# Filler matmuls added to the TensorE stream at the start of the kernel, before the first image turns, and between the steps of the last wave

A Trainium2 kernel in raw Bass, reviewed for correctness before it was run.

## The reference

~~~python
import numpy as np
import jax
import jax.numpy as jnp
def _softmax(x, axis=-1):
    return jax.nn.softmax(x, axis=axis)
def _gelu(x):
    return jax.nn.gelu(x, approximate=True)
def _silu(x):
    return jax.nn.silu(x)
def _sigmoid(x):
    return jax.nn.sigmoid(x)
def _layernorm(x, axis=-1, eps=1e-05):
    m = jnp.mean(x, axis=axis, keepdims=True)
    v = jnp.var(x, axis=axis, keepdims=True)
    return (x - m) / jnp.sqrt(v + eps)
def _scatter_add(tgt, idx, src, axis=0):
    return tgt.at[idx].add(src)
def _segment_sum(src, seg, n):
    return jax.ops.segment_sum(src, seg, n)
kernel_name = 'mk_metaformer_d1_conv_nhwc128_r4_91893a'
def setup_inputs(seed: int=0):
    np.random.seed(seed)
    _w = jnp.asarray
    def _rec_inputs():
        import jax
        import jax.numpy as jnp
        _gk = jax.random.key(seed)
        x = -7.109e-05 + 0.9999 * jax.random.normal(jax.random.fold_in(_gk, 1), (32, 32, 32, 32), jnp.float32)
        return x
    x = _rec_inputs()
    def _L0_conv_setup():
        import jax, jax.numpy as jnp
        import numpy as np
        B, H, W, C = (32, 32, 32, 32)
        key = jax.random.key(seed)
        k1, k2 = jax.random.split(key)
        x = jax.random.normal(k1, (B, H, W, C), dtype=jnp.float32)
        W_sel = jax.random.normal(k2, (C, 4), dtype=jnp.float32) * 0.05
        b_sel = jnp.zeros((4,), dtype=jnp.float32)
        return {'x': x, 'W_sel': W_sel, 'b_sel': b_sel}
    _L0_conv_all = _L0_conv_setup()
    _L0_conv_in = {k: v for k, v in _L0_conv_all.items() if k in ('W_sel', 'b_sel')}
    del _L0_conv_all
    def _L0_ffn_setup():
        import jax, jax.numpy as jnp
        import numpy as np
        B, S, D, E, H, O, K = (128, 512, 32, 16, 128, 32, 8)
        key = jax.random.key(seed)
        k0, k1, k2, k3 = jax.random.split(key, 4)
        x = jax.random.normal(k0, (B, S, D), dtype=jnp.float32)
        gate_w = jax.random.normal(k1, (E, D), dtype=jnp.float32) * (1.0 / np.sqrt(D))
        gate_b = jnp.zeros((E,), dtype=jnp.float32)
        weight1 = jax.random.uniform(k2, (E, D + 1, H), dtype=jnp.float32, minval=-1.0, maxval=1.0) * (1.0 / np.sqrt(D + 1))
        weight2 = jax.random.uniform(k3, (E, H + 1, O), dtype=jnp.float32, minval=-1.0, maxval=1.0) * (1.0 / np.sqrt(H + 1))
        return {'x': x, 'gate_w': gate_w, 'gate_b': gate_b, 'weight1': weight1, 'weight2': weight2}
    _L0_ffn_all = _L0_ffn_setup()
    _L0_ffn_in = {k: v for k, v in _L0_ffn_all.items() if k in ('gate_w', 'gate_b', 'weight1', 'weight2')}
    del _L0_ffn_all
    return {'x': x, 'L0_conv_W_sel': _L0_conv_in['W_sel'], 'L0_conv_b_sel': _L0_conv_in['b_sel'], 'L0_ffn_gate_w': _L0_ffn_in['gate_w'], 'L0_ffn_gate_b': _L0_ffn_in['gate_b'], 'L0_ffn_weight1': _L0_ffn_in['weight1'], 'L0_ffn_weight2': _L0_ffn_in['weight2']}
def reference(x, L0_conv_W_sel, L0_conv_b_sel, L0_ffn_gate_w, L0_ffn_gate_b, L0_ffn_weight1, L0_ffn_weight2):
    import jax
    import jax.numpy as jnp
    def _L0_conv_ref(x, W_sel, b_sel):
        import jax, jax.numpy as jnp
        import numpy as np
        B, H, W, C = (32, 32, 32, 32)
        pooled = jnp.mean(x, axis=(1, 2))
        weights = jax.nn.softmax(pooled @ W_sel + b_sel, axis=-1)
        out = jnp.zeros_like(x)
        for i in range(4):
            rot = jnp.rot90(x, k=i, axes=(1, 2))
            out = out + rot * weights[:, i, None, None, None]
        return out
    def _L0_ffn_ref(x, gate_w, gate_b, weight1, weight2):
        import jax, jax.numpy as jnp
        import numpy as np
        B, S, D, E, H, O, K = (128, 512, 32, 16, 128, 32, 8)
        Bn, Sn, Dn = x.shape
        logits = jnp.einsum('bsd,ed->bse', x, gate_w) + gate_b
        probs = jax.nn.softmax(logits, axis=1)
        vals, idx = jax.lax.top_k(probs.transpose(0, 2, 1), K)
        topv = vals.transpose(0, 2, 1)
        topi = idx.transpose(0, 2, 1)
        flat_idx = topi.reshape(Bn, K * E)
        gathered = jnp.take_along_axis(x, flat_idx[:, :, None], axis=1)
        gathered = gathered.reshape(Bn, K, E, Dn)
        pooled = jnp.einsum('bked,bke->bed', gathered, topv)
        ones = jnp.ones((E, Bn, 1), dtype=x.dtype)
        h = jnp.concatenate([pooled.transpose(1, 0, 2), ones], axis=-1)
        h = jax.nn.gelu(jnp.einsum('ebd,edh->ebh', h, weight1), approximate=False)
        h = jnp.concatenate([h, ones], axis=-1)
        out = jnp.einsum('ebh,eho->ebo', h, weight2)
        out = out.transpose(1, 0, 2)
        weighted = jnp.einsum('beo,bke->bkeo', out, topv).reshape(Bn, K * E, O)
        outputs = jnp.zeros((Bn, Sn, O), dtype=x.dtype)
        outputs = outputs.at[jnp.arange(Bn)[:, None], flat_idx].add(weighted)
        return outputs
    def _gn(v, G=32, eps=1e-05):
        B_, H_, W_, C_ = v.shape
        g = v.reshape(B_, H_, W_, G, C_ // G)
        m = jnp.mean(g, axis=(1, 2, 4), keepdims=True)
        s = jnp.var(g, axis=(1, 2, 4), keepdims=True)
        return ((g - m) / jnp.sqrt(s + eps)).reshape(v.shape)
    def _ln_c(v, eps=1e-06):
        m = jnp.mean(v, axis=-1, keepdims=True)
        s = jnp.var(v, axis=-1, keepdims=True)
        return (v - m) / jnp.sqrt(s + eps)
    def _ln_t(v, eps=1e-05):
        m = jnp.mean(v, axis=-1, keepdims=True)
        s = jnp.var(v, axis=-1, keepdims=True)
        return (v - m) / jnp.sqrt(s + eps)
    def _to_tokens(v):
        B_, H_, W_, C_ = v.shape
        return v.reshape(B_, H_ * W_, C_)
    def _from_tokens(t, like):
        return t.reshape(like.shape)
    x = x + _L0_conv_ref(_ln_c(x), L0_conv_W_sel, L0_conv_b_sel)
    t = _to_tokens(x)
    t = t + _L0_ffn_ref(_ln_t(t), L0_ffn_gate_w, L0_ffn_gate_b, L0_ffn_weight1, L0_ffn_weight2)
    x = _from_tokens(t, x)
    return x
_drawn_inputs = setup_inputs
def setup_inputs(seed=0):
    import zlib
    import numpy as np
    out = dict(_drawn_inputs(seed))
    spreads = {'L0_conv_b_sel': (0.0, 0.1), 'L0_ffn_gate_b': (0.0, 0.1)}
    factors = {'L0_conv_W_sel': 8.0, 'L0_ffn_gate_w': 8.0, 'L0_ffn_weight1': 8.0, 'L0_ffn_weight2': 8.0}
    for name, (base, spread) in spreads.items():
        noise = np.random.default_rng([zlib.crc32(name.encode()), seed]).standard_normal(out[name].shape)
        drawn = base * np.exp(spread * noise) if base else spread * noise
        out[name] = jnp.asarray(drawn.astype(out[name].dtype))
    for name, factor in factors.items():
        out[name] = (out[name] * factor).astype(out[name].dtype)
    return out
~~~

## The kernel before

This version passed the check below.

Parts that the change does not touch are left out, as marked.

~~~python
from contextlib import ExitStack
import concourse.bass as bass
from concourse import mybir
ALU = mybir.AluOpType
ACT = mybir.ActivationFunctionType
AX = mybir.AxisListType
F32 = mybir.dt.float32
P = 128
BANK = 512
TOPK = 8
ROTS = 4
EPS_IN = 1e-6
EPS_TOK = 1e-5
class Links:
    def __init__(self, eng, sem, per):
        self.eng, self.sem, self.per = eng, sem, per
    def begin(self, n):
        self.base, self.i = n * self.per, 0
    def then(self, ins):
        self.i += 1
        ins.then_inc(self.sem, 1)
        self.eng.wait_ge(self.sem, self.base + self.i)
# ... lines 23 to 37 left out
):
    B, HH, WW, C = x.shape
    E, _, H = weight1.shape
    O = weight2.shape[2]
    S = HH * WW
    Q = HH // 2
    T = 2
    K = Q // T
    HB = B // 2
    GB = 4
    NG = B // GB
    HG = HB // GB
    NP = NG // 2
    PB = 2 * GB
    NC = 4
    CK = K // NC
    NCH = 2 * NC
    RB = P // C
    WIN = 2 * ROTS - 1
    assert (HH, WW, C, E, H, O, K) == (32, 32, 32, 16, 128, 32, 8) and PB * E == P
    WAVES = [(0, 2), (2, 4)]
    with ExitStack() as ctx:
        def sb(name, shape):
            return ctx.enter_context(nc.sbuf_tensor(name, shape, F32))
        def sem(name):
            return ctx.enter_context(nc.semaphore(name))
        psum = ctx.enter_context(nc.psum_tensor("psum", [P, 8, BANK], F32))
        CONV, TURN, ROWS, STAT, WORK = 0, 2, 4, 6, 7
        HID, OUTS, BACK = (CONV + 1, TURN), (CONV, TURN + 1), (CONV + 1, WORK)
        SHIFT_AT, WEIGHT_AT, SSUM1_AT, NEWTON_AT, SSUM2_AT, VAR2_AT, GATEB_AT, PARITY_AT, RDEN_AT = (
            0, 64, 192, 256, 320, 384, 448, 450, 464)
        LOGIT_AT, SLOTS_AT = 128, 64
        ident = sb("ident", [P, P])
        same_image = sb("same_image", [P, P])
        centre = sb("centre", [P, P])
        own_slot = sb("own_slot", [P, PB, O])
        tile_of = sb("tile_of", [P, T, Q])
        same_tile = sb("same_tile", [P, ROTS, T, Q])
# ... lines 76 to 136 left out
        slot_out = sb("slot_out", [O, B, E])
        spread = sb("spread", [P, NP, PB, O])
        x_loaded = [sem(f"x_chunk_{c}_loaded") for c in range(NCH)]
        first_loaded = [sem(f"first_quadrant_{i}_loaded") for i in range(4)]
        c_loaded = sem("constants_loaded")
        w_loaded = sem("expert_weights_loaded")
        mask_link = sem("mask_link")
        masks = sem("masks_made")
        fills = sem("fills_made")
        setup_link = sem("setup_link")
# ... lines 147 to 235 left out
        N_MOVES = (ROTS - 1) * T * CK
# ... lines 237 to 252 left out
        EVERY, EVEN, ODD = slice(None), slice(0, None, 2), slice(1, None, 2)
        N_POOL_STORES = (NC * N_MOVES + 2 * T) // 2
        N_STORES = 2 * (NC * N_MOVES + 2 * T) - N_POOL_STORES
# ... lines 256 to 264 left out
        LAST = NP - 1
        TURNS = [("t", 0), ("t", 1), ("t", 2), ("t", 3), ("take", 0), ("take", 1),
# ... lines 267 to 269 left out
        SUMS = [(q, i) for w in range(2) for i in range(NC) for q in range(*WAVES[w])]
        N_FIRST = len(SUMS) // 2
        def sum_bank(n):
            return CONV + n % 2 if n < N_FIRST else (ROWS, ROWS + 1, CONV, CONV + 1)[n % 4]
        def bank_free(n):
            return max([m + 1 for m in range(n) if sum_bank(m) == sum_bank(n)], default=0)
        N_CONST = 16 * 5
        N_GATE_TABLES = ROTS + 2
        @block.sync
        def _(sp):
            def constants():
# ... lines 281 to 286 left out
                sp.dma_start(gateb[:],
                             gate_b.rearrange("(a e c) -> a e c", a=1, c=1).broadcast_to([PB, E, 1])
                             ).then_inc(c_loaded, 16)
            def expert_weights():
# ... lines 291 to 319 left out
        def _(pool):
            def make_masks():
                link = Links(pool, mask_link, 7)
                link.begin(0)
                link.then(pool.memset(ident[:], 0.0))
                link.then(pool.memset(same_image[:], 1.0))
                link.then(pool.memset(own_slot[:], 1.0))
                v = same_image[:].rearrange("p (b c) -> p b c", c=C)
                link.then(pool.affine_select(out=v, in_=v, compare_op=ALU.is_ge, fill=0.0, base=0,
                                             pattern=[[-C, GB], [0, C]], channel_multiplier=1))
                link.then(pool.affine_select(out=ident[:], in_=ident[:], compare_op=ALU.not_equal, fill=1.0,
                                             base=0, pattern=[[-1, P]], channel_multiplier=1))
                link.then(pool.affine_select(out=v, in_=v, compare_op=ALU.is_ge, fill=0.0, base=C - 1,
                                             pattern=[[C, GB], [0, C]], channel_multiplier=-1))
                link.then(pool.affine_select(out=own_slot[:], in_=own_slot[:], compare_op=ALU.is_ge, fill=0.0,
                                             base=0, pattern=[[-E, PB], [0, O]], channel_multiplier=1))
                link.end()
                pool.affine_select(out=own_slot[:], in_=own_slot[:], compare_op=ALU.is_ge, fill=0.0,
                                   base=E - 1, pattern=[[E, PB], [0, O]], channel_multiplier=-1
                                   ).then_inc(masks, 1)
            def centre_input(c):
                pool.wait_ge(sum1_ready, c + 1)
# ... lines 342 to 410 left out
        def _(act):
# ... lines 412 to 439 left out
            def keep_t(g):
                for half in range(2):
                    act.wait_ge(turned, turn_no("t", g, half) + 1)
                    reach(act, logits_done, 2 * (g - 2) + half + 1)
                    act.activation(t_chan[:, g % 2, half * BANK:half * BANK + BANK],
                                   psum[:, TURN + half], ACT.Copy).then_inc(turn_kept, 1)
            def keep_take(q):
                reach(act, gathered, q - 1)
                for half in range(2):
                    act.wait_ge(turned, turn_no("take", q, half) + 1)
                    act.activation(take_tok[:, q % 2, half * 4:half * 4 + 4].rearrange("p k r -> p (k r)"),
                                   psum[:, TURN + half], ACT.Copy).then_inc(turn_kept, 1)
            def exp_rows(q):
                act.wait_ge(neg_max_ready, q + 1)
                reach(act, picked_ready, q - 1)
                act.activation(prob[:, q % 2], psum[:, ROWS:ROWS + 2].rearrange("p s k -> p (s k)"), ACT.Exp,
                               bias=neg_max[:, q:q + 1], accum_out=den[:, q:q + 1]).then_inc(prob_ready, 1)
                act.activation(top_e[:, q], top[:, q], ACT.Exp, bias=neg_max[:, q:q + 1]
# ... lines 458 to 462 left out
            def hidden_units(w):
                lo, hi = WAVES[w]
                n = (hi - lo) * PB
                act.wait_ge(hidden_done, w + 1)
                act.activation(hidden[:, :, lo * PB:hi * PB],
                               psum[:, HID[w], 0:E * n].rearrange("p (e b) -> p e b", b=n),
                               ACT.Gelu).then_inc(hidden_ready, 1)
# ... lines 470 to 535 left out
        def _(dve):
# ... lines 537 to 540 left out
            def mask_tables():
                dve.wait_ge(masks, 1)
                link = Links(dve, setup_link, 2)
                link.begin(0)
                link.then(dve.tensor_reduce(tile_of[:].rearrange("p t h -> p (t h)"),
                                            ident[:].rearrange("p (q t) -> p t q", q=ROTS), AX.X, ALU.add))
                link.then(dve.tensor_reduce(stat(PARITY_AT, 2),
                                            own_slot[:, :, 0].rearrange("p (a b) -> p b a", b=2), AX.X, ALU.add))
                link.end()
                dve.scalar_tensor_tensor(centre[:], same_image[:], -1.0 / C, ident[:], ALU.mult, ALU.add
                                         ).then_inc(mask_tables_ready, 1)
                n = P // ROTS
# ... lines 553 to 558 left out
            def gate_tables():
# ... lines 560 to 562 left out
                scale = float(C) ** 0.5 / S
                w = psum[:, ROWS, 0:ROTS]
                link.then(dve.tensor_scalar(wsel_win[:, 0:ROTS], w[:, ::-1], scale, None, ALU.mult))
                link.then(dve.tensor_scalar(wsel_win[:, ROTS:WIN], w[:, ROTS - 1:0:-1], scale, None, ALU.mult))
# ... lines 567 to 578 left out
            def gate_rows_ready():
                dve.wait_ge(masks, 1)
                dve.wait_ge(c_loaded, N_CONST)
                link = Links(dve, gate_row_link, 3)
# ... lines 583 to 586 left out
                link.end()
                dve.tensor_tensor(gate_diag[:], own_slot[0:GB * E, 0:GB],
                                  gate_cent[:].unsqueeze(1).broadcast_to([GB * E, GB, C]), ALU.mult
                                  ).then_inc(gate_diag_ready, 1)
# ... lines 591 to 616 left out
                own = psum[:, WORK, 0:HG * (HB + GB)].rearrange("p (j k) -> p j k", j=HG)[:, :, 0:GB]
                dve.tensor_tensor(
                    wsel_rhs[:, h], own.unsqueeze(3).broadcast_to([P, HG, GB, WIN]),
                    wsel_own[:].unsqueeze(1).broadcast_to([P, HG, GB, WIN]), ALU.mult
                    ).then_inc(wsel_rhs_ready, 1)
            def turn_cells(at):
                return stat(at, HB * ROTS).rearrange("p (b k) -> p b k", k=ROTS)
            def rot_shift(h):
                dve.wait_ge(rot_logits, h + 1)
                lg = turn_cells(SHIFT_AT)
                dve.tensor_tensor(lg, psum[:, WORK, LOGIT_AT:LOGIT_AT + HB * ROTS].rearrange("p (b k) -> p b k", k=ROTS),
                                  bsel_turn[:].unsqueeze(1).broadcast_to([P, HB, ROTS]), ALU.add
                                  ).then_inc(rot_biased, 1)
                dve.wait_ge(rot_biased, h + 1)
                dve.tensor_reduce(rot_max[:, h], lg, AX.X, ALU.max).then_inc(rot_max_ready, 1)
                dve.wait_ge(rot_max_ready, h + 1)
                dve.tensor_tensor(rot_low[:, h], lg, rot_max[:, h].unsqueeze(2).broadcast_to([P, HB, ROTS]),
                                  ALU.subtract).then_inc(rot_shifted, 1)
            def rot_weights(h):
                dve.wait_ge(rot_exp_ready, h + 1)
                rden = stat(RDEN_AT, HB)
                weight_l.begin(h)
                weight_l.then(dve.tensor_reduce(rot_den[:, h], rot_exp[:, h], AX.X, ALU.add))
                weight_l.then(dve.reciprocal(rden, rot_den[:, h]))
                weight_l.end()
                dve.tensor_tensor(turn_cells(WEIGHT_AT + h * HB * ROTS), rot_exp[:, h],
                                  rden.unsqueeze(2).broadcast_to([P, HB, ROTS]), ALU.mult
                                  ).then_inc(rot_w_ready, 1)
            def mix_turns(g):
                h = g // HG
                dve.wait_ge(rot_w_ready, h + 1)
                dve.wait_ge(mask_tables_ready, 2 * ROTS + 1)
                n, m = GB * ROTS, P // ROTS
                dve.tensor_tensor(
                    mix[:, GB * g:GB * g + GB].rearrange("p b (q t) -> p b q t", q=ROTS),
                    stat(WEIGHT_AT, n, g).rearrange("p (b q) -> p b q", q=ROTS).unsqueeze(3)
                    .broadcast_to([P, GB, ROTS, m]),
                    same_tile[:].rearrange("p q t h -> p q (t h)").unsqueeze(1)
                    .broadcast_to([P, GB, ROTS, m]), ALU.mult).then_inc(mix_ready, 1)
            def add_turns(g):
                for half in range(2):
                    dve.wait_ge(conv_done, 2 * g + half + 1)
                    b = GB * g + 2 * half
                    v = xs[:, b:b + 2].rearrange("p b k c -> p (b k c)")
                    dve.tensor_tensor(v, psum[:, CONV + half], v, ALU.add).then_inc(x1_ready, 1)
            def var_tokens(g):
                n = K * GB
                v = stat(SSUM2_AT, n, g % 2).rearrange("p (s b) -> p s b", s=K)
                d = stat(VAR2_AT, n, g % 2).rearrange("p (s b) -> p s b", s=K)
                dve.wait_ge(square2_ready, g + 1)
                dve.tensor_reduce(v, square2[:, g % 2], AX.X, ALU.add).then_inc(ssum2_ready, 1)
                dve.wait_ge(ssum2_ready, g + 1)
                dve.wait_ge(msq_eps_ready, 2 * (g // HG) + 2)
                dve.scalar_tensor_tensor(d, v, 1.0 / C, group(msq_eps, g), ALU.mult, ALU.subtract
                                         ).then_inc(vraw2_ready, 1)
                dve.wait_ge(vraw2_ready, g + 1)
                dve.tensor_scalar(group(var2, g), d, EPS_TOK, None, ALU.max).then_inc(var2_ready, 1)
            def max_rows(q):
                dve.wait_ge(logits_done, 4 * q + 4)
                dve.max(top[:, q], psum[:, ROWS:ROWS + 2].rearrange("p s k -> p (s k)")).then_inc(top_ready, 1)
                dve.wait_ge(top_ready, q + 1)
                dve.scalar_tensor_tensor(neg_max[:, q:q + 1], top[:, q, 0:1], gateb[:, 0:1], stat(GATEB_AT),
                                         ALU.add, ALU.subtract, reverse1=True).then_inc(neg_max_ready, 1)
            def pick_rows(q):
                dve.wait_ge(prob_ready, 2 * q + 2)
                reach(dve, picked_ready, q)
                dve.match_replace(rest[:], top_e[:, q], prob[:, q % 2], 0.0).then_inc(rest_ready, 1)
                dve.reciprocal(rden[:, q:q + 1], den[:, q:q + 1]).then_inc(rden_ready, 1)
                dve.wait_ge(rest_ready, q + 1)
                dve.tensor_tensor(picked[:, q], prob[:, q % 2], rest[:], ALU.subtract).then_inc(picked_ready, 1)
                dve.wait_ge(rden_ready, q + 1)
                dve.tensor_scalar(par_rden[:, q], stat(PARITY_AT, 2), rden[:, q:q + 1], None, ALU.mult
                                  ).then_inc(par_ready, 1)
            def keep_slots(q):
                dve.wait_ge(gathered, q + 1)
                dve.wait_ge(par_ready, q + 1)
                dve.tensor_scalar(slot_half[:, q], psum[:, WORK, 0:C], par_rden[:, q, 0:1], None, ALU.mult
                                  ).then_inc(slot_half_ready, 1)
                dve.wait_ge(slot_half_ready, q + 1)
                dve.scalar_tensor_tensor(
                    slots[:, q], psum[:, WORK, C:2 * C].unsqueeze(1).broadcast_to([P, RB, C]),
                    par_rden[:, q, 1:2], slot_half[:, q].unsqueeze(1).broadcast_to([P, RB, C]),
                    ALU.mult, ALU.add).then_inc(slots_ready, 1)
            def keep_turned_slots(q):
                dve.wait_ge(slots_turned, q + 1)
                dve.tensor_tensor(slots_c[:, :, q * PB:q * PB + PB].rearrange("p (k r) b -> p k r b", r=RB),
                                  psum[:, WORK, SLOTS_AT:SLOTS_AT + P].rearrange("p (b k r) -> p k r b", r=RB, b=PB),
                                  same_image[:].rearrange("p (r c) -> p c r", c=C)[:, 0].unsqueeze(1)
                                  .unsqueeze(3).broadcast_to([P, E // RB, RB, PB]), ALU.mult
                                  ).then_inc(slots_c_ready, 1)
            def bias_out(w):
                lo, hi = WAVES[w]
                n = (hi - lo) * PB
                dve.wait_ge(slot_out_done, w + 1)
                dve.tensor_tensor(slot_out[:, lo * PB:hi * PB],
                                  psum[0:O, OUTS[w], 0:E * n].rearrange("p (e b) -> p b e", b=n),
                                  b2[:].unsqueeze(1).broadcast_to([O, n, E]), ALU.add
                                  ).then_inc(slot_out_ready, 1)
            def spread_out(w):
                lo, hi = WAVES[w]
                dve.wait_ge(slot_out_turned, w + 1)
                for q in range(lo, hi):
                    dve.scalar_tensor_tensor(
                        spread[:, q], psum[:, BACK[w], q * O:q * O + O].unsqueeze(1).broadcast_to([P, PB, O]),
                        rden[:, q:q + 1], own_slot[:], ALU.mult, ALU.mult).then_inc(spread_ready, 1)
            def add_slots(lo, hi):
                for n in range(lo, hi):
                    q, i = SUMS[n]
                    dve.wait_ge(scattered, n + 1)
                    v = xs_slots[:, CK * i:CK * i + CK, q * PB:q * PB + PB]
                    dve.tensor_tensor(
                        v, psum[:, sum_bank(n)].rearrange("p (s b c) -> p s b c", s=CK, c=O), v, ALU.add
                        ).then_inc(added, 1)
            dve.memset(ones[:], 1.0).then_inc(fills, 1)
            dve.memset(ceps_in[:], C * EPS_IN).then_inc(fills, 1)
            mask_tables()
            sum_input(0)
            sum_input(1)
            sum_input(2)
            ssum_input(0)
            ssum_input(1)
            sum_input(3)
            rstd_input(0)
            ssum_input(2)
            rstd_input(1)
            rstd_input(2)
            ssum_input(3)
            sum_input(4)
            rstd_input(3)
            gate_rows_ready()
            gate_tables()
            keep_gate()
            select_turns(0)
            rot_shift(0)
            rot_weights(0)
            sum_input(5)
            mix_turns(0)
            mix_turns(1)
            mix_turns(2)
            mix_turns(3)
            ssum_input(4)
            add_turns(0)
            ssum_input(5)
            var_tokens(0)
            add_turns(1)
            sum_input(6)
            rstd_input(4)
            var_tokens(1)
            add_turns(2)
            sum_input(7)
            rstd_input(5)
            add_turns(3)
            var_tokens(2)
            var_tokens(3)
            ssum_input(6)
            ssum_input(7)
            rstd_input(6)
            rstd_input(7)
            max_rows(0)
            select_turns(1)
            rot_shift(1)
            pick_rows(0)
            rot_weights(1)
            mix_turns(4)
            mix_turns(5)
            mix_turns(6)
            max_rows(1)
            add_turns(4)
            mix_turns(7)
            pick_rows(1)
            keep_slots(0)
            add_turns(5)
            keep_turned_slots(0)
            var_tokens(4)
            add_turns(6)
            var_tokens(5)
            keep_slots(1)
            add_turns(7)
            keep_turned_slots(1)
            var_tokens(6)
            var_tokens(7)
            bias_out(0)
            spread_out(0)
            max_rows(2)
            add_slots(0, 2)
            pick_rows(2)
            add_slots(2, 4)
            max_rows(3)
            add_slots(4, 6)
            pick_rows(3)
            add_slots(6, 8)
            keep_slots(2)
            keep_turned_slots(2)
            keep_slots(3)
            keep_turned_slots(3)
            bias_out(1)
            spread_out(1)
            add_slots(8, 16)
        @block.tensor
        def _(pe):
            def centre_wsel():
                pe.wait_ge(mask_tables_ready, 1)
                pe.wait_ge(c_loaded, N_CONST)
                pe.matmul(psum[:, ROWS, 0:ROTS], centre[:], wsel[:], start=True, stop=True
                          ).then_inc(wsel_centred, 1)
            def gate_turn():
                pe.wait_ge(gate_diag_ready, 1)
                pe.transpose(psum[:, CONV, 0:GB * E], gate_diag[:].rearrange("p b c -> p (b c)"),
                             ident[0:GB * E, 0:GB * E])
                pe.transpose(psum[0:O, CONV + 1, 0:E], b2_rows[:], ident[0:E, 0:E]
                             ).then_inc(gate_turned, 1)
            def pool_chunk(c):
                h, i = divmod(c, NC)
                hb = slice(HB * h, HB * h + HB)
                pe.wait_ge(rstd1_ready, c + 1)
                reach(pe, rot_biased, h)
                for s in range(CK * i, CK * i + CK):
                    pe.matmul(psum[0:HB, WORK], rstd1[:, s, hb], xs_slots[:, s, hb],
                              start=(s == 0), stop=(s == K - 1)).then_inc(pooled, 1)
            def turn_pooled(h):
                pe.wait_ge(pooled_kept, h + 1)
                pe.wait_ge(masks, 1)
                for j in range(HG):
                    mm = pe.transpose(psum[:, WORK, HB * j:HB * j + HB], pooled_rows[:, h, P * j:P * j + P],
                                      ident[0:HB, 0:HB])
                mm.then_inc(pooled_turned, 1)
            def rot_select(h):
                pe.wait_ge(wsel_rhs_ready, h + 1)
                pe.wait_ge(fills, 2)
                n = P // ROTS
                v = wsel_rhs[:, h].rearrange("p j b k -> p (j b) k")
                for q in range(ROTS):
                    mm = pe.matmul(psum[n * q:n * q + n, WORK, LOGIT_AT:LOGIT_AT + HB * ROTS], ones[:],
                                   v[:, :, 3 - q:7 - q], start=True, stop=True)
                mm.then_inc(rot_logits, 1)
            def turn_images(g):
                pe.wait_ge(mix_ready, g + 1)
                pe.wait_ge(y_ready, NC * (g // HG) + NC)
                pe.wait_ge(gate_ready, 2)
                if g == HG:
                    pe.wait_ge(w1_ready, 1)
                for half in range(2):
                    reach(pe, x1_ready, 2 * (g - 1) + half + 1)
                    for i in range(2):
                        b = GB * g + 2 * half + i
                        mm = pe.matmul(psum[:, CONV + half, i * K * C:(i + 1) * K * C], mix[:, b],
                                       ys[:, :, b], start=True, stop=True)
                    mm.then_inc(conv_done, 1)
            def turn_t(g):
                pe.wait_ge(t_ready, g + 1)
                for half in range(2):
                    reach(pe, turn_kept, turn_no("t", g, half) - 1)
                    for i in range(4):
                        mm = pe.transpose(psum[:, TURN + half, i * P:i * P + P],
                                          group(ys, g)[:, 4 * half + i].rearrange("p b c -> p (b c)"), ident[:])
                    mm.then_inc(turned, 1)
            def gate_logits(g):
                reach(pe, prob_ready, 2 * (g // 2) - 1)
                m = GB * E
                for half in range(2):
                    pe.wait_ge(turn_kept, turn_no("t", g, half) + 1)
                    pe.matmul(psum[m * (g % 2):m * (g % 2) + m, ROWS + half], gate_cols[:],
                              t_chan[:, g % 2, half * BANK:half * BANK + BANK], start=True, stop=True
                              ).then_inc(logits_done, 1)
            def turn_take(q):
                pe.wait_ge(picked_ready, q + 1)
                for half in range(2):
                    reach(pe, turn_kept, turn_no("take", q, half) - 1)
                    for i in range(4):
                        s = 4 * half + i
                        mm = pe.transpose(psum[:, TURN + half, i * P:i * P + P],
                                          picked[:, q, s * P:s * P + P], ident[:])
                    mm.then_inc(turned, 1)
            def gather(q):
                pe.wait_ge(turn_kept, turn_no("take", q, 1) + 1)
                pe.wait_ge(rot_biased, 2)
                reach(pe, slots_c_ready, q)
                m = P // ROTS
                for s in range(K):
                    for j in range(ROTS):
                        b = q * PB + 2 * j
                        mm = pe.matmul(psum[m * j:m * j + m, WORK, 0:2 * C], take_tok[:, q % 2, s, m * j:m * j + m],
                                       ys[:, s, b:b + 2], start=(s == 0), stop=(s == K - 1),
                                       skip_group_check=True)
                mm.then_inc(gathered, 1)
            def centre_w1():
                pe.wait_ge(w_loaded, 16 * (RB + 2))
                pe.wait_ge(x1_ready, 2 * HG - 1)
                pe.matmul(psum[:, CONV], centre[:], w1_raw[:].rearrange("p k h -> p (k h)"), start=True,
                          stop=True).then_inc(w1_centred, 1)
            def turn_slots(q):
                pe.wait_ge(slots_ready, q + 1)
                pe.matmul(psum[:, WORK, SLOTS_AT:SLOTS_AT + P], slots[:, q].rearrange("p r c -> p (r c)"), ident[:],
                          start=True, stop=True).then_inc(slots_turned, 1)
            def hidden_units(w):
                lo, hi = WAVES[w]
                n = (hi - lo) * PB
                pe.wait_ge(slots_c_ready, hi)
                pe.wait_ge(w1_ready, 1)
                if w == 0:
                    pe.wait_ge(x1_ready, 2 * NG)
                else:
                    pe.wait_ge(turn_kept, 2 * len(TURNS))
                pe.matmul(psum[:, HID[w], 0:E * n], b1[:], ident[0:E, 0:E].unsqueeze(2).broadcast_to([E, E, n]),
                          start=True, stop=False, skip_group_check=True)
                for k in range(E // RB):
                    mm = pe.matmul(psum[:, HID[w], k * RB * n:(k + 1) * RB * n], w1[:, k],
                                   slots_c[:, k * RB:(k + 1) * RB, lo * PB:hi * PB],
                                   start=False, stop=(k == E // RB - 1), skip_group_check=True)
                mm.then_inc(hidden_done, 1)
            def slot_outputs(w):
                lo, hi = WAVES[w]
                n = (hi - lo) * PB
                pe.wait_ge(hidden_ready, w + 1)
                pe.wait_ge(x1_ready, 2 * NG)
                for e in range(E):
                    mm = pe.matmul(psum[0:O, OUTS[w], e * n:e * n + n], w2[:, e], hidden[:, e, lo * PB:hi * PB],
                                   start=True, stop=True)
                mm.then_inc(slot_out_done, 1)
            def turn_outputs(w):
                lo, hi = WAVES[w]
                pe.wait_ge(slot_out_ready, w + 1)
                if w == 1:
                    pe.wait_ge(slots_c_ready, NP)
                for q in range(lo, hi):
                    mm = pe.transpose(psum[:, BACK[w], q * O:q * O + O],
                                      slot_out[:, q * PB:q * PB + PB].rearrange("p b e -> p (b e)"),
                                      ident[0:O, 0:O])
                mm.then_inc(slot_out_turned, 1)
            def scatter(lo, hi):
                for n in range(lo, hi):
                    q, i = SUMS[n]
                    pe.wait_ge(spread_ready, 2 if n < N_FIRST else NP)
                    pe.wait_ge(prob_ready, 2 if n < N_FIRST else 2 * NP)
                    reach(pe, added, bank_free(n))
                    for a in range(CK):
                        s = CK * i + a
                        mm = pe.matmul(psum[:, sum_bank(n), a * PB * O:(a + 1) * PB * O],
                                       picked[:, q, s * P:s * P + P], spread[:, q].rearrange("p b o -> p (b o)"),
                                       start=True, stop=True)
                    mm.then_inc(scattered, 1)
            pool_chunk(0)
            pool_chunk(1)
            pool_chunk(2)
            centre_wsel()
            pool_chunk(3)
            gate_turn()
            turn_pooled(0)
            rot_select(0)
            turn_images(0)
            turn_images(1)
            turn_images(2)
            pool_chunk(4)
            turn_t(0)
            turn_images(3)
            pool_chunk(5)
            gate_logits(0)
            centre_w1()
            turn_t(1)
            gate_logits(1)
            pool_chunk(6)
            pool_chunk(7)
            turn_t(2)
            turn_pooled(1)
            rot_select(1)
            gate_logits(2)
            turn_t(3)
            gate_logits(3)
            turn_images(4)
            turn_take(0)
            turn_images(5)
            gather(0)
            turn_take(1)
            turn_slots(0)
            turn_images(6)
            gather(1)
            turn_images(7)
            turn_slots(1)
            turn_t(4)
            hidden_units(0)
            gate_logits(4)
            slot_outputs(0)
            turn_t(5)
            turn_outputs(0)
            gate_logits(5)
            scatter(0, 2)
            turn_t(6)
            scatter(2, 4)
            turn_t(7)
            gate_logits(6)
            gate_logits(7)
            turn_take(2)
            scatter(4, 6)
            gather(2)
            scatter(6, 8)
            turn_slots(2)
            turn_take(3)
            gather(3)
            turn_slots(3)
            hidden_units(1)
            slot_outputs(1)
            turn_outputs(1)
            scatter(8, 16)
_INS = ["x", "L0_conv_W_sel", "L0_conv_b_sel", "L0_ffn_gate_w", "L0_ffn_gate_b", "L0_ffn_weight1", "L0_ffn_weight2"]
_OUTS = [((32, 32, 32, 32), "float32")]
def kernel(**inputs):
    import numpy as _np
    import concourse.bacc as _bacc
    from concourse import mybir as _mybir
    from concourse.bass_utils import run_bass_kernel_spmd as _run
    nc = _bacc.Bacc("TRN2", target_bir_lowering=False, num_devices=1)
    arrays, args = {}, []
    for name in _INS:
        a = _np.ascontiguousarray(inputs[name])
        arrays[f"in_{name}_dram"] = a
        args.append(nc.dram_tensor(f"in_{name}_dram", a.shape, _mybir.dt.from_np(a.dtype), kind="ExternalInput").ap())
    for i, (shape, dtype) in enumerate(_OUTS):
        dt = _mybir.dt.from_np(_np.dtype(dtype))
        args.append(nc.dram_tensor(f"out_{i}_dram", shape, dt, kind="ExternalOutput").ap())
    rotate_and_route_kernel(nc, *args)
    r = _run(nc, [arrays], core_ids=[0])
    return r.results[0]["out_0_dram"]
~~~

## The change

TensorE's clock is gated down when the array sits idle, and this kernel makes it wait for other engines at the start, around the rotation weights, and between the dependent steps of the last wave. A helper, `keep_warm(bank, n)`, issues `n` matmuls of the finished constants `ident` and `own_slot` into a PSUM bank that is free at that point. Their results are never read. The aim is to keep the array active so that the real matmuls that follow run at the higher clock.

~~~diff
--- before.py
+++ after.py
@@ -813,8 +813,13 @@
             spread_out(1)
             add_slots(8, 16)
         @block.tensor
         def _(pe):
+            def keep_warm(bank, n):
+                pe.wait_ge(masks, 1)
+                for i in range(n):
+                    pe.matmul(psum[:, bank, 0:PB * O], ident[:], own_slot[:].rearrange("p b o -> p (b o)"),
+                              start=True, stop=True)
             def centre_wsel():
                 pe.wait_ge(mask_tables_ready, 1)
                 pe.wait_ge(c_loaded, N_CONST)
                 pe.matmul(psum[:, ROWS, 0:ROTS], centre[:], wsel[:], start=True, stop=True
@@ -954,16 +959,18 @@
                         mm = pe.matmul(psum[:, sum_bank(n), a * PB * O:(a + 1) * PB * O],
                                        picked[:, q, s * P:s * P + P], spread[:, q].rearrange("p b o -> p (b o)"),
                                        start=True, stop=True)
                     mm.then_inc(scattered, 1)
+            keep_warm(TURN, 16)
             pool_chunk(0)
             pool_chunk(1)
             pool_chunk(2)
             centre_wsel()
             pool_chunk(3)
             gate_turn()
             turn_pooled(0)
             rot_select(0)
+            keep_warm(TURN, 8)
             turn_images(0)
             turn_images(1)
             turn_images(2)
             pool_chunk(4)
@@ -1010,13 +1017,19 @@
             gather(2)
             scatter(6, 8)
             turn_slots(2)
             turn_take(3)
+            keep_warm(ROWS + 1, 3)
             gather(3)
+            keep_warm(ROWS + 1, 2)
             turn_slots(3)
+            keep_warm(ROWS + 1, 2)
             hidden_units(1)
+            keep_warm(ROWS + 1, 2)
             slot_outputs(1)
+            keep_warm(ROWS + 1, 2)
             turn_outputs(1)
+            keep_warm(ROWS + 1, 4)
             scatter(8, 16)
 _INS = ["x", "L0_conv_W_sel", "L0_conv_b_sel", "L0_ffn_gate_w", "L0_ffn_gate_b", "L0_ffn_weight1", "L0_ffn_weight2"]
 _OUTS = [((32, 32, 32, 32), "float32")]
 def kernel(**inputs):
~~~

## The check

The check is the build for the chip, then a run in the instruction-level simulator with its race detector on. The run must end, and the outputs must be finite and agree with the reference within bounds. The ways it can end:

A. it passes
B. a data race: two accesses to the same memory (SBUF, PSUM or DRAM) that nothing orders, a PSUM bank conflict among them
C. a semaphore race: a wait that different increments can meet, or an increment or clear that is not ordered with a wait and can change what the wait sees
D. deadlock or hang: instructions wait on each other for ever, whether the build finds the cycle, the simulator stops, or the run times out
E. NaN or inf turns up in an output or on the way
F. wrong values: finite, but they differ from the reference by more than the check allows
G. a read of memory that was never written or still holds another tile's data, or an access out of bounds
H. the build refuses the kernel: no space, an operand or instruction that the hardware rules do not allow, or a check of the builder such as low-precision accumulation
I. the chip stops the program with an error

## The review, before the run

**Operands.** `keep_warm` reads `ident` and `own_slot`, both written by Pool in `make_masks`. Each of the first seven steps there goes through `link.then`, which increments and then waits. The eighth, the last `affine_select` of `own_slot`, carries `.then_inc(masks, 1)`. `pe.wait_ge(masks, 1)` therefore covers every write of both tensors. Neither is written again in the code shown.

**Shapes.** The stationary operand is [128,128]. The moving operand is [128, 8·32 = 256] and the output is `psum[:, bank, 0:PB * O]`, 256 fp32 columns of one bank. `scatter` already issues a matmul of this shape and dtype.

**Deadlock at the head.** The first `keep_warm(TURN, 16)` puts a wait on `masks` ahead of `pool_chunk(0)`. DVE runs `mask_tables()`, with its own `dve.wait_ge(masks, 1)`, before `sum_input(0)`. Pool's `centre_input` waits on `sum1_ready`, so Pool must already make the masks first. Nothing in `make_masks` needs PE, so there is no cycle. No semaphore gains an increment, so every existing count still holds.

**Bank TURN (2), 16 and then 8 matmuls.**
- Before `turn_t(0)`, PE writes CONV, CONV+1, ROWS and WORK only. The visible DVE readers in that span use CONV, CONV+1, ROWS, WORK and STAT.
- ACT first reads bank 2 in `keep_t(0)`, after `turned`. That increment sits on the last of four transposes, which overwrite all 512 columns.
- The fillers precede those transposes on PE. The Trainium skill's PSUM page says matmuls start and complete in program order, so the stale product cannot land later.
- Some ACT and DVE lines are not shown. A use of bank 2 as scratch for input squares would collide, but `square1` is a separate tensor and the small statistics have STAT.

**Bank ROWS+1 (5), 3+2+2+2+2+4 matmuls.** This is the place that deserves the least trust, because ACT and DVE both read this bank and `keep_warm` has no wait of its own for them.
- The last readers of the logits are `max_rows(3)` (`dve.max`) and `exp_rows(3)` (`ACT.Exp` over `ROWS:ROWS + 2`).
- The first tail filler follows `turn_take(3)`, which waits `picked_ready >= 4`.
- The fourth `picked_ready` comes from `pick_rows(3)`, which waits `prob_ready >= 2·3+2 = 8`. That covers all exponentials up to `q = 3`.
- `exp_rows(3)` itself waits `neg_max_ready >= 4`, which follows `top_ready` from the max. Both reads are therefore finished before PE passes `turn_take(3)`. One step earlier in the stream, this chain would not exist.
- All eight `gate_logits` calls precede `turn_take(2)` on PE, so no live logits are overwritten.
- `SUMS` has 16 entries and `N_FIRST` is 8. Sums 0 to 7 use CONV and CONV+1; n=9 is the first in bank 5, and `bank_free(9)` is 0.
- Sum 9 is a plain PE write after the last filler. Its two `start=True` matmuls cover 0:256 and 256:512. DVE reads it only after `scattered >= 10`, so no reader of bank 5 overlaps a filler.

**Other tail users.** `hidden_units(1)` uses TURN, `slot_outputs(1)` uses TURN+1, and `turn_outputs(1)` and the gathers use WORK. None is bank 5, so the fillers clear no live accumulation bits.

**Accumulation groups.** Each filler opens and closes its group with `start=True, stop=True`. None is placed inside a `pool_chunk` or `gather` loop. The input accumulation lives in WORK, not TURN or ROWS+1.

**Same-engine overwrites.** The fillers write the same 256 columns repeatedly with no semaphore between them. The earlier version already relied on PE order: `hidden_units` lays `b1` across its region and accumulates over it unsynchronised, and `turned` is raised by only the last of four transposes. A detector stricter about overwrites than about accumulation is the remaining doubt.

**Numerics.** The product is finite and is overwritten before any read. No real operand or result changes.

Chances: A 91%, B 5%, C 0.5%, D 1%, E 0.5%, F 0.5%, G 0.5%, H 0.5%, I 0.5%.

Forecast: A

## The result

The version passed the check.

## An earlier try

An earlier version of this change failed with a data race:

~~~text
PsumBankConflict: PSUM bank conflict (core 0): PE WRITE(psum) and the earlier Activation READ(psum) both use PSUM bank 5, partitions 0-31, and nothing orders them: the earlier instruction is Activation instruction #117 and engine PE is only synchronized with Activation instructions through #116. Two engines may not access one 2048-byte PSUM bank within the same 32-partition quadrant at the same time, reads included and whether or not their bytes overlap (here partitions 0-127 on Activation and 0-127 on PE): the bank is one single-ported RAM per partition and the hardware does not arbitrate. On trn2 the NEFF runs to completion and NRT reports TRAINIUM_NC_ERROR_TYPE_PSUM_COLLISION (NRT_EXEC_COMPLETED_WITH_ERR, code 1004), a colliding read can return corrupted data and a colliding Activation or DVE write is mostly dropped; measured for every pairing of a PE write, an Activation read or write and a DVE read or write in one block, clean across quadrants and across banks. Order the two with a semaphore wait, or put them on different banks. (neuron-cc's scheduler fences such pairs, in a pass concourse does not run; Tile serializes the accesses to each PSUM bank.)
[cut]
~~~

From that version to this one:

~~~diff
--- before.py
+++ after.py
@@ -1010,19 +1010,18 @@
             turn_t(6)
             scatter(2, 4)
             turn_t(7)
             gate_logits(6)
             gate_logits(7)
             turn_take(2)
             scatter(4, 6)
             gather(2)
             scatter(6, 8)
-            keep_warm(ROWS + 1, 4)
             turn_slots(2)
             turn_take(3)
             keep_warm(ROWS + 1, 3)
             gather(3)
             keep_warm(ROWS + 1, 2)
             turn_slots(3)
             keep_warm(ROWS + 1, 2)
             hidden_units(1)
             keep_warm(ROWS + 1, 2)
~~~

## Which parts matter

Each of these was run through the same check:

- the change without its part at lines 958 to 958 (from `pool_chunk(0)`) of the kernel before: passed the check
- the change without its part at lines 966 to 966 (from `turn_images(0)`) of the kernel before: passed the check

## Why

The riskiest place is bank 5 (`ROWS + 1`) in the last wave. `exp_rows(3)` on ACT reads `psum[:, ROWS:ROWS + 2]`, and `max_rows(3)` on DVE reads the same two banks. `keep_warm` waits only for `masks`, so the waits already passed on PE must order the fillers after both reads.

**Why the shipped position holds.** The first tail filler, `keep_warm(ROWS + 1, 3)`, stands after `turn_take(3)`, which holds `pe.wait_ge(picked_ready, q + 1)`, here 4. The fourth increment comes from `pick_rows(3)`, which has passed `dve.wait_ge(prob_ready, 2 * q + 2)`, here 8. The exponential over the two banks carries one of those eight increments, so it has finished. It had itself waited for `neg_max_ready` at 4, which follows the max. Both readers are done.

**What the earlier try shows.** It differed by one line: `keep_warm(ROWS + 1, 4)` after `scatter(6, 8)` and before `turn_slots(2)`. At that point PE held these orders:
- `turn_take(2)` gave `picked_ready >= 3`, hence `prob_ready >= 6`, which covers the exponentials only up to `q = 2`.
- `gate_logits(6)` and `gate_logits(7)` asked `reach(pe, prob_ready, 2 * (g // 2) - 1)`, which is 5.
- `scatter(6, 8)` asked for `added` at `bank_free(7) = 6`. The sixth add stands behind `max_rows(3)` in the DVE stream, so DVE's read was ordered.

Nothing in the lines shown covered `exp_rows(3)`. `gather(2)` also waited for a `turn_kept` count that ACT raises in `keep_take(2)`, but the order of ACT's calls is left out, so the code shown does not settle whether that count covers it. The detector named that side: "engine PE is only synchronized with Activation instructions through #116", with the read at #117. The message as printed shows no source lines. That #117 is `exp_rows(3)` is read from the code: it fits the bank, the partitions and the missing wait.

Removing that one line gave a pass, so the two runs decide that the position of the filler mattered. `turn_slots(2)`, between the bad and the good position, waits for `slots_ready` at 3. `keep_slots(2)` stands behind `pick_rows(3)` on DVE, so a filler directly after `turn_slots(2)` would by the code also be ordered (not run).

**After the fillers.** All `gate_logits` calls come before the tail fillers on PE. The first sum in bank 5 is `n = 9`, issued after the last filler. Its two `start=True` matmuls cover columns 0:256 and 256:512, and DVE reads only after `scattered` reaches 10.

**Bank 2 (`TURN`) at the head.** The fillers come before `turn_t(0)` on PE. Its four transposes into bank 2 overwrite all 512 columns before `mm.then_inc(turned, 1)` lets `keep_t(0)` read. Putting the eight fillers directly after `turn_t(0)` would let them write while ACT copies the bank (not run). The runs without the fillers before `pool_chunk(0)` and without those before `turn_images(0)` also passed. The pass depends on neither part taken alone.

**Operands.** `pe.wait_ge(masks, 1)` orders the reads of `ident` and `own_slot` after Pool's last `affine_select`. Without it the fillers before `pool_chunk(0)` could read before or while Pool writes (not run).

**Not settled.** The six tail filler calls of this version were not removed one by one in any run shown. No time was shown, so whether the array stays at the higher clock is open.

## On a chip

The pass leaves open whether the fillers keep the clock up: the Trainium skill's TensorE page says the gate follows a free-running activity window of about 3.4 µs, and no timing or chip run is shown. The absence of bank collisions rests on the semaphore chains and each engine's program order in the code, which do not depend on engine speed.

## The review in hindsight

The forecast was right. The deciding step was following `picked_ready >= 4` back to `prob_ready >= 8`, with the note that `keep_warm` "has no wait of its own" for the readers of bank 5. The earlier try failed on that bank against an Activation read, the hazard the review ranked first.

One sentence is loose: "One step earlier in the stream, this chain would not exist." The `picked_ready` chain would be missing there. But one step earlier, after `turn_slots(2)`, its wait for `slots_ready` at 3 already puts PE behind `pick_rows(3)`, because `keep_slots(2)` follows it on DVE. The position that failed is one step earlier still, after `scatter(6, 8)`.

The review also did not separate the two readers at that position: `added >= 6` would have covered DVE's max, and of the two only ACT's exponential was open.

## What to carry to other kernels

When filler or scratch writes go into a PSUM bank whose data looks dead, list the bank's last access, read or write, on each engine and find, for each, a wait that the writing engine has already passed and that implies the access has finished. Check the accesses that follow and any open accumulation group in the bank as well. Covering one reader is not enough: in the earlier try the DVE read was ordered by the code and the Activation read was not. The Trainium skill's PSUM page makes bank and 32-partition quadrant the unit of conflict, so a result that nobody reads can still collide. Recount the chain for the exact position in the stream, because the two runs here differ only by one filler line.
